# A change to a kernel

A Trainium2 kernel in Tile for eight cores. Each change is traced through the code before it is run; then its result is given, and at the end why.

## The inputs

From the reference program:

~~~python
kernel_name = 'mk_adj_resnorm_d1_adj_r2_b74223'
_drawn_inputs = setup_float32
def setup_float32(seed: int=0):
    np.random.seed(seed)
    _w = jnp.asarray
    def _rec_inputs():
        import jax
        import jax.numpy as jnp
        _gk = jax.random.key(0)
        x = -0.000125 + 0.9999 * jax.random.normal(jax.random.fold_in(_gk, 1), (16, 512, 512), jnp.float32)
        _a = jax.random.bernoulli(jax.random.fold_in(_gk, 2), 0.0078125, (16, 512, 512))
        _a = jnp.logical_or(_a, jnp.swapaxes(_a, -1, -2))
        _a = jnp.logical_or(_a, jnp.eye(512, dtype=bool))
        _af = _a.astype(jnp.float32)
        _af = _af * jax.random.uniform(jax.random.fold_in(_gk, 3), (16, 512, 512), jnp.float32, 0.05, 0.999994)
        adj = _af
        return (x, adj)
    x, adj = _rec_inputs()
    def _L0_gnn_setup():
        import jax, jax.numpy as jnp
        import numpy as np
        B, N, H, E = (64, 256, 512, 4)
        BN_EPS = 1e-05
        key = jax.random.key(0)
        ks = jax.random.split(key, 6)
        x = jax.random.normal(ks[0], (B, N, H), dtype=jnp.float32)
        adj = jax.random.uniform(ks[1], (B, N, N), dtype=jnp.float32)
        stdv = 1.0 / np.sqrt(H)
        expert_w = jax.random.uniform(ks[2], (E, H, H), minval=-stdv, maxval=stdv, dtype=jnp.float32)
        r_std = 1.0 / np.sqrt(H)
        router_w = jax.random.uniform(ks[3], (H, E), minval=-r_std, maxval=r_std, dtype=jnp.float32)
        router_b = jax.random.uniform(ks[4], (E,), minval=-r_std, maxval=r_std, dtype=jnp.float32)
        bn_gamma = jnp.ones((E, H), dtype=jnp.float32)
        bn_beta = jnp.zeros((E, H), dtype=jnp.float32)
        return {'x': x, 'adj': adj, 'router_w': router_w, 'router_b': router_b, 'expert_w': expert_w, 'bn_gamma': bn_gamma, 'bn_beta': bn_beta}
    _L0_gnn_all = _L0_gnn_setup()
    _L0_gnn_in = {k: v for k, v in _L0_gnn_all.items() if k in ('router_w', 'router_b', 'expert_w', 'bn_gamma', 'bn_beta')}
    del _L0_gnn_all
    return {'x': x, 'adj': adj, 'L0_gnn_router_w': _L0_gnn_in['router_w'], 'L0_gnn_router_b': _L0_gnn_in['router_b'], 'L0_gnn_expert_w': _L0_gnn_in['expert_w'], 'L0_gnn_bn_gamma': _L0_gnn_in['bn_gamma'], 'L0_gnn_bn_beta': _L0_gnn_in['bn_beta']}
def setup_float32(seed=0):
    import zlib
    import numpy as np
    out = dict(_drawn_inputs(seed))
    spreads = {'L0_gnn_bn_gamma': (1.0, 0.2), 'L0_gnn_bn_beta': (0.0, 0.1)}
    factors = {}
    for name, (base, spread) in spreads.items():
        noise = np.random.default_rng([zlib.crc32(name.encode()), seed]).standard_normal(out[name].shape)
        drawn = base * np.exp(spread * noise) if base else spread * noise
        out[name] = jnp.asarray(drawn.astype(out[name].dtype))
    for name, factor in factors.items():
        out[name] = (out[name] * factor).astype(out[name].dtype)
    return out
def setup_inputs():
    return {k: jnp.asarray(v).astype(jnp.bfloat16) for k, v in setup_float32(0).items()}
~~~

## The kernel

This version passes the check below.

~~~python
import contextlib
import numpy as np
from concourse import bass, mybir
from concourse.libnrt import PhysicalAddress, get_dma_mask_from_physical, logical_to_physical_core_id
BF = mybir.dt.bfloat16
F32 = mybir.dt.float32
U32 = mybir.dt.uint32
AF = mybir.ActivationFunctionType
ALU = mybir.AluOpType
AX = mybir.AxisListType
ET = mybir.EngineType
EPS = 1e-5
MSGS = [(0, 0, 1), (0, 1, 1), (0, 2, 1), (0, 3, 1), (1, 0, 2), (1, 2, 2)]
NMSG = len(MSGS)
NEAR, FAR = (1, 4, 5), (2, 3, 6, 7)
SEMS = [(0, (r,)) for r in NEAR + FAR] + [(1, NEAR)] + [(1, (r,)) for r in FAR] + [(i, g) for i in range(2, NMSG) for g in (NEAR, FAR)]
NSEM = 3 + len(SEMS)
SPLIT = ((0, 0), (0, 1))
WARM = (512, 512, 512, 256)
LAST = ((0, 192), (192, 384), (384, 512))
ROWS = 7 + len(LAST)
ACT_KC = 3
SUB_KC = (0, 1, 2)
def _sem(i, r):
    return 3 + next(k for k, (m, g) in enumerate(SEMS) if m == i and r in g)
def input_shard_spec():
    s = (("core_a", "core_b", "hbm"), None, None)
    return {"x": s, "adj": s}
def _consts():
    c = np.zeros((128, 160), np.float32)
    c[:, 0:128] = np.eye(128, dtype=np.float32)
    for p in range(128):
        row = min(p % ROWS, 7)
        for j in range(2):
            c[p, 128 + j * 4 + row % 4] = 1.0
        c[p, 144] = row // 4
        c[p, 145:149] = range(4)
    return c
def kernel(tc, ins, outs):
    nc = tc.nc
    out = outs[0]
    x_d, adj_d = ins["x"], ins["adj"]
    rw_d, rb_d = ins["L0_gnn_router_w"], ins["L0_gnn_router_b"]
    w_d, gam_d, bet_d = ins["L0_gnn_expert_w"], ins["L0_gnn_bn_gamma"], ins["L0_gnn_bn_beta"]
    cst_d = nc.inline_tensor(_consts(), name="gnn_consts")
    out_v = out.rearrange("b (p t) k -> p b t k", t=4)
    x_v = x_d.rearrange("b (p t) h -> b p t h", t=4)
    adj_v = adj_d.rearrange("b (p t) m -> b p t m", t=4)
    w_v = w_d.rearrange("e (c p) k -> p e c k", p=128)
    with contextlib.ExitStack() as es:
        sb = es.enter_context(tc.sbuf_pool(name="sb", bufs=1))
        ps_mm = es.enter_context(tc.psum_pool(name="psmm", bufs=6))
        ps_s = es.enter_context(tc.psum_pool(name="pss", bufs=2))
        def T(shape, dt, name):
            return sb.tile(shape, dt, name=name)
        adj = [T([128, 4, 512], BF, f"adj{b}") for b in range(2)]
        x = [T([128, 4, 512], BF, f"x{b}") for b in range(2)]
        adjT = [T([128, 4, 512], BF, f"adjT{b}") for b in range(2)]
        PT = [T([128, 4, 512], BF, f"PT{b}") for b in range(2)]
        W = [T([128, 4, 512], BF, f"W{b}") for b in range(2)]
        oT = [T([128, 4, 512], BF, "oT0")]
        yT = [T([128, 4, 512], BF, f"yT{b}") for b in range(2)]
        yo = [T([128, n, 512], BF, f"yo{i}") for i, (_, _, n) in enumerate(MSGS)]
        rx = [[T([128, n, 512], BF, f"rx{r}_{i}") for i, (_, _, n) in enumerate(MSGS)] for r in range(1, 8)]
        cst = T([128, 160], F32, "cst")
        ident = cst[:, 0:128]
        identb = T([128, 128], BF, "identb")
        onesb = T([128, 512], BF, "onesb")
        ones = T([128, 128], F32, "ones")
        eps = T([128, 1], F32, "eps")
        warm = T([128, 1], F32, "warm")
        rw = T([128, 4, 4], BF, "rw")
        rwf = T([128, 4, 4], F32, "rwf")
        prod = [T([128, 5, 4], F32, f"prod{b}") for b in range(2)]
        rb = T([1, 4], BF, "rb")
        gb = T([128, 2, 4, 4], BF, "gb")
        gbs = T([128, 2, 2, 4, 4], F32, "gbs")
        gbT = T([128, 2, 2, 4], F32, "gbT")
        s8 = [T([128, 8], F32, f"s8_{b}") for b in range(2)]
        mx8 = [T([128, 8], F32, f"mx8_{b}") for b in range(2)]
        idx8 = [T([128, 8], U32, f"idx8_{b}") for b in range(2)]
        idf = T([128, 2], F32, "idf")
        idd = T([ROWS, 1], F32, "idd")
        oh = T([128, 2, 4], F32, "oh")
        pts = [T([128, 4], F32, f"pts{b}") for b in range(2)]
        ptb = [T([128, 4, 2], BF, f"ptb{b}") for b in range(2)]
        st1 = T([128, ROWS], F32, "st1")
        st2 = T([128, ROWS], F32, "st2")
        pay0 = T([ROWS, 1], F32, "pay0")
        pay1 = T([ROWS, 128], F32, "pay1")
        pay2 = T([ROWS, 128], F32, "pay2")
        recv0 = T([8 * ROWS, 1], F32, "recv0")
        recv1 = T([8 * ROWS, 128], F32, "recv1")
        recv2 = T([8 * ROWS, 128], F32, "recv2")
        sel = T([8 * ROWS, 2, 4], BF, "sel")
        sels = T([8 * ROWS, 2, 4], F32, "sels")
        cnt = T([128, 2], F32, "cnt")
        rc = T([128, 2], F32, "rc")
        mean = T([128, 2, 4], F32, "mean")
        m2 = T([128, 2, 4], F32, "m2")
        rs = T([128, 2, 4], F32, "rs")
        betb = T([128, 2, 4], BF, "betb")
        nbeta = T([128, 2, 4], F32, "nbeta")
        junk = T([128, 512], BF, "junk")
        oG = [T([128, 4, 512], BF, f"oG{b}") for b in range(2)]
        nmg = T([128, 2, 4], F32, "nmg")
        shared = [recv0[:], recv1[:], recv2[:]] + [t[:] for r in rx for t in r]
        with tc.collective(replica_groups=[list(range(8))], shared_outs=shared, sems=NSEM + 1) as cc:
            with tc.manual_schedule(engines={ET.PE, ET.DVE, ET.Activation}):
                for t in range(4):
                    nc.sync.dma_start(out=adj[0][:, t:t + 1, :], in_=adj_v[0, :, t:t + 1, :])
                for s0, ns in ((0, 1), (1, 1), (2, 2)):
                    nc.sync.dma_start(out=x[0][:, s0:s0 + ns, :], in_=x_v[0, :, s0:s0 + ns, :])
                nc.sync.dma_start(out=rb[:], in_=rb_d[:].unsqueeze(0))
                nc.sync.dma_start(out=rw[:], in_=rw_d.rearrange("(c p) e -> p c e", p=128))
                nc.sync.dma_start(out=adj[1][:], in_=adj_v[1])
                nc.sync.dma_start(out=x[1][:], in_=x_v[1])
                for g, src in enumerate((gam_d, bet_d)):
                    nc.sync.dma_start(out=gb[:, g, :, :], in_=src.rearrange("e (c p) -> p e c", p=128))
                nc.gpsimd.memset(identb[:], 0.0)
                nc.gpsimd.affine_select(out=identb[:], in_=identb[:], compare_op=ALU.not_equal, fill=1.0, base=0, pattern=[[-1, 128]], channel_multiplier=1)
                nc.gpsimd.dma_start(out=cst[:], in_=cst_d[:, :])
                nc.vector.memset(onesb[:], 1.0)
                nc.vector.memset(eps[:], EPS)
                nc.vector.memset(ones[:], 1.0)
                nc.vector.memset(st1[:, 8:ROWS], 0.0)
                for b in range(2):
                    nc.vector.memset(s8[b][:], -3.0e38)
                    nc.vector.memset(prod[b][:, 4, :], 0.0)
                nc.scalar.activation(warm[:], eps[:], AF.Abs_reciprocal_sqrt)
                wps = ps_s.tile([128, 512], F32, name="wps", tag="s")
                for n in WARM:
                    nc.tensor.matmul(wps[:, 0:n], lhsT=onesb[:, 0:128], rhs=onesb[:, 0:n], start=True, stop=True)
                def transposes(b):
                    for t in range(4):
                        pt = ps_mm.tile([128, 4, 128], BF, name="pt", tag="mm")
                        for s in range(4):
                            nc.tensor.transpose(pt[:, s, :], adj[b][:, t, s:512:4], identb[:])
                        if b == 1 and t == 0:
                            route(0)
                        if t % 2 == 1:
                            nc.vector.tensor_copy(adjT[b][:, :, t * 128:(t + 1) * 128], pt[:])
                        else:
                            nc.scalar.copy(adjT[b][:, :, t * 128:(t + 1) * 128], pt[:])
                def colsum(b):
                    cs = ps_s.tile([128, 4], F32, name="cs", tag="s")
                    for hc in range(4):
                        for s in range(4):
                            nc.tensor.matmul(cs[:, hc:hc + 1], lhsT=x[b][:, s, hc * 128:(hc + 1) * 128], rhs=onesb[:, 0:1], start=(s == 0), stop=(s == 3))
                    nc.vector.tensor_tensor(prod[b][:, 0:4, :], rwf[:], cs[:].unsqueeze(2).broadcast_to([128, 4, 4]), op=ALU.mult)
                def route(b):
                    sc = ps_s.tile([128, 20], F32, name="sc", tag="s")
                    nc.tensor.matmul(sc[:], lhsT=ones[:], rhs=prod[b][:].rearrange("p c e -> p (c e)"), start=True, stop=True)
                    nc.vector.tensor_reduce(s8[b][:, 0:4], sc[:].rearrange("p (c e) -> p e c", c=5), axis=AX.X, op=ALU.add)
                    nc.vector.max(mx8[b][:], s8[b][:])
                    nc.vector.max_index(idx8[b][:], mx8[b][:], s8[b][:])
                    e = nc.sync.value_load(idx8[b][0:1, 0:1], min_val=0, max_val=3)
                    nc.sync.dma_start(out=W[b][:], in_=w_v[:, bass.ds(e, 1), :, :].rearrange("p o c k -> p (o c) k"))
                    nc.vector.tensor_copy(idf[:, b:b + 1], idx8[b][:, 0:1])
                def pmm(b, ps, hc, s):
                    nc.tensor.matmul(ps[:], lhsT=x[b][:, s, hc * 128:(hc + 1) * 128], rhs=adjT[b][:, s, :], start=(s == 0), stop=(s == 3))
                def evac_p(b, hc, ps):
                    if hc % 2 == 0:
                        nc.vector.tensor_scalar(PT[b][:, hc, :], ps[:], 1.0, 0.0, op0=ALU.mult, op1=ALU.add, accum_out=pts[b][:, hc:hc + 1])
                    else:
                        nc.scalar.activation(PT[b][:, hc, :], ps[:], AF.Identity, accum_out=pts[b][:, hc:hc + 1])
                def split_sums(b):
                    nc.vector.tensor_copy(ptb[b][:, :, 0], pts[b][:])
                    nc.vector.tensor_tensor(ptb[b][:, :, 1], pts[b][:], ptb[b][:, :, 0], op=ALU.subtract)
                def out_sums(b):
                    sm = ps_s.tile([128, 4, 2], F32, name="sm", tag="s")
                    for kc in range(4):
                        for hc in range(4):
                            nc.tensor.matmul(sm[:, kc, :], lhsT=W[b][:, hc, kc * 128:(kc + 1) * 128], rhs=ptb[b][:, hc, :], start=(hc == 0), stop=(hc == 3))
                    nc.vector.tensor_reduce(st1[:, 4 * b:4 * b + 4], sm[:], axis=AX.X, op=ALU.add)
                def square(ps, row, n0, n1):
                    nc.scalar.activation(junk[:, n0:n1], ps[:], AF.Square, accum_out=st2[:, row:row + 1])
                def omm(b, kc, n0, n1, row=None, sq=True):
                    row = 4 * b + kc if row is None else row
                    ps = ps_mm.tile([128, n1 - n0], F32, name="mm", tag="mm")
                    for hc in range(4):
                        nc.tensor.matmul(ps[:], lhsT=W[b][:, hc, kc * 128:(kc + 1) * 128], rhs=PT[b][:, hc, n0:n1], start=(hc == 0), stop=(hc == 3))
                    if sq:
                        square(ps, row, n0, n1)
                    return ps
                def centred(b, kc, n0, n1, src, eng=None):
                    (eng or nc.vector).tensor_scalar(oG[b][:, kc, n0:n1], src[:], mean[:, b, kc:kc + 1], gbT[:, 0, b, kc:kc + 1], op0=ALU.subtract, op1=ALU.mult)
                transposes(0)
                nc.vector.tensor_scalar(rwf[:], rw[:], 1.0 / 512.0, None, op0=ALU.mult)
                for b in range(2):
                    nc.vector.tensor_copy(prod[b][0:1, 4, :], rb[:])
                p0 = [ps_mm.tile([128, 512], F32, name="mm", tag="mm") for _ in range(4)]
                for n0 in (0, 256):
                    for s in range(2):
                        for hc in range(4):
                            nc.tensor.matmul(p0[hc][:, n0:n0 + 256], lhsT=x[0][:, s, hc * 128:(hc + 1) * 128], rhs=adjT[0][:, s, n0:n0 + 256], start=(s == 0 and n0 == 0), stop=False)
                for hc in range(4):
                    for s in range(2, 4):
                        pmm(0, p0[hc], hc, s)
                    if hc == 1:
                        colsum(0)
                    if hc == 2:
                        transposes(1)
                    evac_p(0, hc, p0[hc])
                colsum(1)
                for hc in range(4):
                    ps = ps_mm.tile([128, 512], F32, name="mm", tag="mm")
                    for s in range(4):
                        pmm(1, ps, hc, s)
                    if hc == 0:
                        route(1)
                    evac_p(1, hc, ps)
                nc.vector.tensor_tensor(oh[:], cst[:, 145:149].unsqueeze(1).broadcast_to([128, 2, 4]), idf[:].unsqueeze(2).broadcast_to([128, 2, 4]), op=ALU.is_equal)
                nc.vector.tensor_tensor(idd[:], idf[0:ROWS, 1:2], idf[0:ROWS, 0:1], op=ALU.subtract)
                nc.vector.scalar_tensor_tensor(pay0[:], idd[:], cst[0:ROWS, 144:145], idf[0:ROWS, 0:1], op0=ALU.mult, op1=ALU.add)
                inc = cc.remote_dma_broadcast_einops(recv0[:], pay0[:], remote_sem=cc.sems[0], local_sem=cc.sems[NSEM], repeat="R p c -> S (R p) c")
                cc.wait_inc(cc.sems[0], inc, acquire=[recv0[:]])
                for g in range(2):
                    nc.vector.tensor_tensor(gbs[:, g], gb[:, g].unsqueeze(1).broadcast_to([128, 2, 4, 4]), oh[:].unsqueeze(3).broadcast_to([128, 2, 4, 4]), op=ALU.mult)
                    nc.vector.tensor_reduce(gbT[:, g, :, :], gbs[:, g].rearrange("p j e c -> p j c e"), axis=AX.X, op=ALU.add)
                split_sums(1)
                def raw(kc):
                    ps = omm(0, kc, 0, 512, sq=False)
                    nc.vector.tensor_scalar(oT[0][:, kc, :], ps[:], 1.0, 0.0, op0=ALU.mult, op1=ALU.add, accum_out=st1[:, kc:kc + 1])
                    square(ps, kc, 0, 512)
                raw(0)
                nc.vector.scalar_tensor_tensor(sel[:], idf[0:8 * ROWS, :].unsqueeze(2).broadcast_to([8 * ROWS, 2, 4]), recv0[:], cst[0:8 * ROWS, 128:136].rearrange("p (j w) -> p j w", j=2), op0=ALU.is_equal, op1=ALU.mult)
                raw(1)
                nc.vector.tensor_copy(betb[:], gbT[:, 1, :, :])
                nc.vector.tensor_scalar(nbeta[:], gbT[:, 1, :, :], -1.0, None, op0=ALU.mult)
                raw(2)
                cps = ps_s.tile([128, 2], F32, name="cps", tag="s")
                nc.tensor.matmul(cps[:], lhsT=onesb[0:8 * ROWS, 0:128], rhs=sel[:, :, 0], start=True, stop=True)
                nc.vector.tensor_scalar(cnt[:], cps[:], 512.0, 1.0, op0=ALU.mult, op1=ALU.max)
                nc.vector.reciprocal(rc[:], cnt[:])
                nc.vector.tensor_tensor(sels[:], sel[:], rc[0:8 * ROWS, :].unsqueeze(2).broadcast_to([8 * ROWS, 2, 4]), op=ALU.mult)
                out_sums(1)
                raw(3)
                late = [(1, 0, 0, 512, omm(1, 0, 0, 512))]
                tp = ps_s.tile([ROWS, 128], F32, name="tp", tag="s")
                nc.tensor.transpose(tp[:], st1[:], ident)
                nc.vector.tensor_copy(pay1[:], tp[:])
                inc = cc.remote_dma_broadcast_einops(recv1[:], pay1[:], remote_sem=cc.sems[1], local_sem=cc.sems[NSEM], repeat="R p c -> S (R p) c")
                cc.wait_inc(cc.sems[1], inc, acquire=[recv1[:]])
                late.append((1, 1, 0, 512, omm(1, 1, 0, 512)))
                o12 = omm(1, 2, 0, 512)
                q1 = ps_s.tile([128, 2, 4], F32, name="q1", tag="s")
                nc.tensor.matmul(q1[:].rearrange("p j w -> p (j w)"), lhsT=recv1[:], rhs=sels[:].rearrange("p j w -> p (j w)"), start=True, stop=True)
                nc.vector.tensor_copy(mean[:], q1[:])
                nc.vector.scalar_tensor_tensor(m2[:], mean[:], -1.0, mean[:], op0=ALU.mult, op1=ALU.mult)
                nc.vector.scalar_tensor_tensor(nmg[:], mean[:], -1.0, gbT[:, 0, :, :], op0=ALU.mult, op1=ALU.mult)
                centred(0, 2, 0, 256, oT[0][:, 2, 0:256], nc.gpsimd)
                for a in late:
                    centred(*a)
                o13 = [omm(1, 3, n0, n1, 7 + i) for i, (n0, n1) in enumerate(LAST)]
                tiles = [(b, t) for b in range(2) for t in range(4)]
                z = {}
                def halves(ap):
                    return [ap.rearrange("p (c k) -> p c k", c=4)[:, 0:4:3, :], ap[:, 128:384].rearrange("p (c k) -> p c k", c=2)]
                def z_start(bt):
                    xt = x[bt[0]][:, bt[1], :]
                    if bt in SPLIT:
                        z[bt] = [ps_mm.tile([128, 2, 128], F32, name="mm", tag="mm") for _ in range(2)]
                        for zt, xh in zip(z[bt], halves(xt)):
                            nc.tensor.matmul(zt[:], lhsT=identb[:], rhs=xh, start=True, stop=False)
                    else:
                        z[bt] = [ps_mm.tile([128, 512], F32, name="mm", tag="mm")]
                        nc.tensor.matmul(z[bt][0][:], lhsT=identb[:], rhs=xt, start=True, stop=False)
                    for kc in SUB_KC:
                        nc.tensor.matmul(zs(bt, kc), lhsT=betb[:, bt[0], kc:kc + 1].broadcast_to([128, 128]), rhs=identb[:], start=False, stop=False)
                def zs(bt, kc):
                    if len(z[bt]) == 2:
                        return z[bt][kc in (1, 2)][:, kc // 2, :]
                    return z[bt][0][:, kc * 128:(kc + 1) * 128]
                tp2 = ps_s.tile([ROWS, 128], F32, name="tp2", tag="s")
                nc.tensor.transpose(tp2[:], st2[:], ident)
                z_start(tiles[0])
                nc.scalar.copy(pay2[:], tp2[:])
                inc = cc.remote_dma_broadcast_einops(recv2[:], pay2[:], remote_sem=cc.sems[2], local_sem=cc.sems[NSEM], repeat="R p c -> S (R p) c")
                cc.wait_inc(cc.sems[2], inc, acquire=[recv2[:]])
                cc.wait_inc(cc.sems[NSEM], 3 * nc.gpsimd.remote_dma_broadcast_local_sem_inc, acquire_for_writing=[pay0[:], pay1[:], pay2[:]], block_collective=True)
                for kc in (0, 3, 1):
                    centred(0, kc, 0, 512, oT[0][:, kc, :])
                centred(0, 2, 256, 512, oT[0][:, 2, 256:512])
                def centred_act(b, kc, n0, n1, src):
                    nc.scalar.activation(oG[b][:, kc, n0:n1], src[:], AF.Identity, bias=nmg[:, b, kc:kc + 1], scale=gbT[:, 0, b, kc:kc + 1])
                for (n0, n1), ps in zip(LAST, o13):
                    centred_act(1, 3, n0, n1, ps)
                q2 = ps_s.tile([128, 2, 4], F32, name="q2", tag="s")
                nc.tensor.matmul(q2[:].rearrange("p j w -> p (j w)"), lhsT=ident, rhs=m2[:].rearrange("p j w -> p (j w)"), start=True, stop=False)
                nc.tensor.matmul(q2[:].rearrange("p j w -> p (j w)"), lhsT=recv2[:], rhs=sels[:].rearrange("p j w -> p (j w)"), start=False, stop=True)
                nc.scalar.activation(rs[:], q2[:], AF.Abs_reciprocal_sqrt, bias=eps[:])
                z_start(tiles[1])
                z_start(tiles[2])
                def relu(b, n0, n1, kcs, eng=None):
                    for kc in kcs:
                        if kc == ACT_KC:
                            nc.scalar.activation(yT[b][:, kc, n0:n1], oG[b][:, kc, n0:n1], AF.Relu, bias=gbT[:, 1, b, kc:kc + 1], scale=rs[:, b, kc:kc + 1])
                        else:
                            (eng or nc.vector).tensor_scalar(yT[b][:, kc, n0:n1], oG[b][:, kc, n0:n1], rs[:, b, kc:kc + 1], nbeta[:, b, kc:kc + 1], op0=ALU.mult, op1=ALU.max)
                sm_ = {bt: [T([128, k], F32, f"{n}{bt[0]}{bt[1]}") for n, k in (("bs", 12), ("mv", 2), ("r", 1), ("nm", 1))] for bt in tiles}
                def tile_mm(bt):
                    b, t = bt
                    n = len(z[bt])
                    last = (3, 2) if n == 2 else (2,)
                    for kc in (0, 3, 1, 2):
                        nc.tensor.matmul(zs(bt, kc), lhsT=yT[b][:, kc, t * 128:(t + 1) * 128], rhs=identb[:], start=False, stop=(kc in last))
                def more(k):
                    z_start(tiles[k])
                def stats_part(bt, h):
                    bs = sm_[bt][0]
                    zt = z[bt][h]
                    nc.vector.bn_stats(bs[:, 6 * h:6 * h + 6], zt[:].rearrange("p c k -> p (c k)") if bt in SPLIT else zt[:])
                def stats_end(bt):
                    bs, mv, r_, nm = sm_[bt]
                    nc.vector.bn_aggr(mv[:], bs[:, 0:6 * len(z[bt])])
                    nc.scalar.activation(r_[:], mv[:, 1:2], AF.Abs_reciprocal_sqrt, bias=eps[:])
                def tile_out(bt):
                    bs, mv, r_, nm = sm_[bt]
                    i, u = next((i, bt[1] - t0) for i, (b, t0, n) in enumerate(MSGS) if b == bt[0] and t0 <= bt[1] < t0 + n)
                    nc.vector.scalar_tensor_tensor(nm[:], mv[:, 0:1], -1.0, r_[:], op0=ALU.mult, op1=ALU.mult)
                    if len(z[bt]) == 2:
                        ya, yb = halves(yo[i][:, u, :])
                        za, zb = z[bt]
                        nc.scalar.activation(ya, za[:], AF.Identity, bias=nm[:], scale=r_[:])
                        nc.vector.tensor_scalar(yb, zb[:], mv[:, 0:1], r_[:], op0=ALU.subtract, op1=ALU.mult)
                    else:
                        nc.scalar.activation(yo[i][:, u, :], z[bt][0][:], AF.Identity, bias=nm[:], scale=r_[:])
                relu(0, 0, 128, (3, 0, 1, 2))
                relu(0, 128, 256, (2,), nc.gpsimd)
                relu(0, 256, 512, (2,), nc.gpsimd)
                tile_mm((0, 0))
                relu(0, 128, 256, (3,))
                centred_act(1, 2, 0, 512, o12)
                stats_part((0, 0), 0)
                stats_part((0, 0), 1)
                stats_end((0, 0))
                relu(0, 128, 256, (0, 1))
                tile_mm((0, 1))
                tile_out((0, 0))
                relu(0, 256, 512, (3,))
                stats_part((0, 1), 0)
                stats_part((0, 1), 1)
                stats_end((0, 1))
                relu(0, 256, 512, (0, 1))
                tile_out((0, 1))
                z_start(tiles[3])
                tile_mm((0, 2))
                tile_mm((0, 3))
                z_start(tiles[4])
                z_start(tiles[5])
                stats_part((0, 2), 0)
                stats_end((0, 2))
                relu(1, 0, 512, (0,))
                tile_out((0, 2))
                z_start(tiles[6])
                stats_part((0, 3), 0)
                stats_end((0, 3))
                relu(1, 0, 512, (3, 1))
                tile_out((0, 3))
                z_start(tiles[7])
                relu(1, 0, 512, (2,))
                for t in range(4):
                    tile_mm((1, t))
                stats_part((1, 0), 0)
                stats_end((1, 0))
                for t in range(1, 4):
                    stats_part((1, t), 0)
                    stats_end((1, t))
                    tile_out((1, t - 1))
                tile_out((1, 3))
            def store(r, i, src, eng=nc.sync):
                b, t0, nt = MSGS[i]
                eng.dma_start(out=out_v[:, 2 * r + b, t0:t0 + nt, :], in_=src[:])
            for arm in tc.SwitchCoreId([ET.Pool, ET.SP]):
                rank = arm.logical % 8
                base = arm.logical - rank
                if rank == 0:
                    count = {r: get_dma_mask_from_physical(logical_to_physical_core_id(base + r, arm.node_id_4), arm.pa.phys).bit_count()
                             for r in range(1, 8)}
                    store(0, 0, yo[0])
                    for k, (i, group) in enumerate(SEMS):
                        eng = nc.gpsimd if group[0] in NEAR and (i, group[0]) != (0, 1) else nc.sync
                        if i > 0 and group == NEAR:
                            store(0, i, yo[i], nc.gpsimd)
                        cc.wait_inc(cc.sems[3 + k], sum(count[r] for r in group), acquire=[rx[r - 1][i][:] for r in group])
                        for r in group:
                            store(r, i, rx[r - 1][i], eng)
                else:
                    d = PhysicalAddress.from_phys(logical_to_physical_core_id(base, arm.node_id_4), node_id=arm.node_id_4)
                    mask = get_dma_mask_from_physical(arm.pa.phys, d.phys)
                    for i in range(NMSG):
                        cc.remote_dma(rx[rank - 1][i][:], yo[i][:], remote_sem=cc.sems[_sem(i, rank)],
                                      pid=d.pnc, routing_id=d.rid, dma_engine_mask=mask)
~~~

## The check

Each version is built for the chip and then run in the instruction-level simulator with its race detector on. The run must end, and the outputs must be finite and agree with the reference within bounds. A version can fail by a data race, a semaphore race, a deadlock, NaN or inf, wrong values, a read of memory that it has not written, or a refusal by the build. The simulator fills memory that was never written with NaN and refuses most reads of bytes that still belong to an earlier tile. Tile gives a tile its slot at its first write; tiles of one tag take their slots in the order in which the code first writes them, while other ready work may be reordered; a deadlock over slots is found when the kernel is built.

## Change 1, to the kernel above

~~~diff
--- before.py
+++ after.py
@@ -14,7 +14,7 @@
 NMSG = len(MSGS)
 NEAR, FAR = (1, 4, 5), (2, 3, 6, 7)
 SEMS = [(0, (r,)) for r in NEAR + FAR] + [(1, NEAR)] + [(1, (r,)) for r in FAR] + [(i, g) for i in range(2, NMSG) for g in (NEAR, FAR)]
-NSEM = 3 + len(SEMS)
+NSEM = 10
 SPLIT = ((0, 0), (0, 1))
 WARM = (512, 512, 512, 256)
 LAST = ((0, 192), (192, 384), (384, 512))
@@ -22,7 +22,7 @@
 ACT_KC = 3
 SUB_KC = (0, 1, 2)
 def _sem(i, r):
-    return 3 + next(k for k, (m, g) in enumerate(SEMS) if m == i and r in g)
+    return 2 + r
 def input_shard_spec():
     s = (("core_a", "core_b", "hbm"), None, None)
     return {"x": s, "adj": s}
@@ -383,7 +383,8 @@
                         eng = nc.gpsimd if group[0] in NEAR and (i, group[0]) != (0, 1) else nc.sync
                         if i > 0 and group == NEAR:
                             store(0, i, yo[i], nc.gpsimd)
-                        cc.wait_inc(cc.sems[3 + k], sum(count[r] for r in group), acquire=[rx[r - 1][i][:] for r in group])
+                        for r in group:
+                            cc.wait_inc(cc.sems[_sem(i, r)], count[r], acquire=[rx[r - 1][i][:]])
                         for r in group:
                             store(r, i, rx[r - 1][i], eng)
                 else:
~~~

### Trace

1. The diff, hunk by hunk.
 - `NSEM = 10` replaces `3 + len(SEMS)`. It sets the size `sems=NSEM + 1` and the index of the local semaphore `cc.sems[NSEM]`.
 - `_sem(i, r)` returns `2 + r`, so the message number `i` no longer selects a semaphore.
 - Rank 0 waits once per sender with `count[r]` on `cc.sems[_sem(i, r)]`, instead of once per group with the sum. No buffer, bank, tag or shape changes.

2. Index range. `SEMS` has 7 + 1 + 4 + 8 = 20 entries, so the old `NSEM` was 23. Now `cc.sems` has 11 entries, 0 to 10. The three broadcasts use 0, 1 and 2, senders 1 to 7 use 3 to 9, and the local semaphore is 10. Does any index collide or overrun? Rank 1 gives 3, rank 7 gives 9, and 10 is used only by `local_sem` and its one wait. No collision.

3. Totals. Each sender runs `for i in range(NMSG)` and sends six messages with the same `mask`, so semaphore `2 + r` receives six batches. `count[r]` is the `bit_count()` of a mask computed with the same physical endpoints, which is the number of engines carrying a message. On rank 0, sender 1 appears in entries (0,(1,)), (1,NEAR), (2,NEAR), and so on to (5,NEAR): six waits of `count[1]`. Sender 7 appears in (0,(7,)), (1,(7,)) and (2..5,FAR), also six. Supply equals demand, so no wait starves and the last trip closes. A hang on amounts does not arise.

4. Order of waits. For a given r the entries in `SEMS` run i = 0, 1, 2, 3, 4, 5, the same order as the sender's loop. The k-th wait is therefore meant for the k-th message. The message order agrees on both sides.

5. Can message i+1 satisfy the wait for message i? The sender's only statement is `cc.remote_dma(rx[rank - 1][i][:], yo[i][:], remote_sem=cc.sems[_sem(i, rank)], ... dma_engine_mask=mask)`. Between trip 0 and trip 1 it has no wait on the completion of message 0; it needs only `yo[1]`, written by `tile_out((0, 1))`. Rank 0 sends nothing back that would hold trip 1. So messages 0 and 1 can be in flight together, and both increment semaphore `2 + rank`.

6. What such a wait proves. The Trainium skill's page "DMA: Bandwidth & Descriptors" says that participating engines finish independently, each posting its own increment, and that two in-flight DMAs sharing a semaphore let a wait pass before the earlier one has fully landed, because early increments of the later fill the count. Take a mask of two engines, A and B, with `count[1]` = 2. A finishes message 0 and then message 1, giving value 2, while B has not landed its share of message 0. The wait for message 0 is met, `acquire=[rx[0][0][:]]` is granted, and `store(1, 0, rx[0][0], ...)` reads rows not yet landed.

7. Does a mask of one engine save it? With a single engine, the strongly ordered increment lands after every earlier write of that engine, so cumulative counts would be exact. The printed lines do not give the masks; `get_dma_mask_from_physical` is outside the file. Yet the kernel takes `bit_count()` per sender, which allows for several engines. Even the middle trips (i = 2 and 3) have no handshake, so the question recurs at every message but the last if any of the seven masks has more than one bit.

8. Does time separation close it? `yo[0]` to `yo[3]` are produced by consecutive `tile_out` calls with some compute between them. That makes the overlap unlikely but orders nothing; a detector working from happens-before edges sees two increments able to meet one wait. Before the change every pair of message and sender had a semaphore that no other message of that sender used, and a group wait demanded the full sum, so the ambiguity did not exist.

9. The other shared semaphore. `cc.sems[NSEM]` takes three broadcasts, but is waited on once with `3 * ...`, the whole total, so partial counts cannot pass it. The renumbering leaves it sound.

10. Stores. `eng` and the store loop are unchanged, and each `rx` tile is acquired by its own wait before its store. No operand becomes illegal, no SBUF grows, and fewer semaphores are requested.

11. Weighing. Indices, amounts and wait order agree, so hang and refusal are unlikely. The fault is the reuse of one semaphore by up to six unhandshaked messages of a sender, where increments from a later message can meet an earlier wait. A data race on `rx` would be its consequence, but the ambiguous wait comes first. The forecast is a semaphore race; the remaining doubt is the unseen masks and whether the detector treats one sender's messages as ordered.

Verdict before the run: it fails with a semaphore race (chance of passing: 17 in 100).

### Result

The version failed with a semaphore race.

~~~text
concourse.bass_interp.WorkerRaceCondition: Worker process crashed during simulation: 1 (exit code 1)
Worker 1 raised bass_rust.SemaphoreRace: SP (I-19180) waits for semaphore $104 collective_3_88 >= 16, which can be met by core 1 (I-840) (incremented it to 16) and also by core 1 (I-845) (incremented it to 96): on hardware the wait may pass after either.
~~~

## Trying a fix

Steps 5 and 6 found this. SP's wait for 16 is rank 0's `count[1]` for message 0; core 1's I-840 reaches 16, and I-845, likely message 5, reaches 6 * 16 = 96. One wait must count all six messages before any `rx` tile of that sender is read.

~~~diff
--- before.py
+++ after.py
@@ -384,6 +384,6 @@
                         if i > 0 and group == NEAR:
                             store(0, i, yo[i], nc.gpsimd)
-                        for r in group:
-                            cc.wait_inc(cc.sems[_sem(i, r)], count[r], acquire=[rx[r - 1][i][:]])
+                        for r in group if i == 0 else ():
+                            cc.wait_inc(cc.sems[_sem(i, r)], NMSG * count[r], acquire=[t[:] for t in rx[r - 1]])
                         for r in group:
                             store(r, i, rx[r - 1][i], eng)
~~~

The seven entries with `i == 0` name each sender once and come first, so every later store is covered. The total `NMSG * count[r]` leaves no uncounted increment, and one semaphore per sender stays. Senders need nothing from rank 0's stores, so the longer wait closes no cycle. For sender 1 both SP and Pool now wait on one semaphore, a small new risk. No space is added. Chance of passing: 90 in 100.

The patched version passed the check.

The run confirms that one wait for the six messages' total leaves no race; it was simulated, not run on a chip. The patch cures the fault but holds message 0's store until message 5 lands, giving up that overlap and the per-message waits. "One wait must count all six messages" is too strong: a semaphore per message also served. "a small new risk" is false: SP and Pool already waited on sender 1's semaphore.

## Why change 1 failed

For a wait for at least a count on a semaphore raised by remote messages, as here, an increment that the wait leaves out is safe only when it is ordered after the wait or after the increments that the wait counts. `return 2 + r` breaks this, because a sender's later messages add to the same semaphore and nothing orders them in either way.

The send loop had no handshake before the change either. There `_sem` found its semaphore by `m == i and r in g`, and the wait took `sum(count[r] for r in group)`, so no increment on it was left out.

A chip could be harmed too, though that was not run: a count of 16 likely means 16 engines, and early completions of a later message could stand in for a missing share of message 0.

The trace in hindsight. The forecast was right. Step 5 decided it: the sender has no wait between its messages that shows an earlier one landed or rank 0's wait met, so nothing orders a later increment against the first wait. The partial fill of step 6 is the harm on a chip; the message reports only the missing order. The totals of step 3 hold, and the patched version, which waits for the whole of each, ends. Steps 7 and 11 left open the masks, which are not printed; the 16 per message makes several engines likely, and nothing is ordered across engines. The result also settles the other doubt in step 11: from send order alone the detector does not take a sender's later increments as ordered after its earlier ones, nor after the receiver's wait.

To carry over. When semaphores are merged so that several remote messages of one sender share one, check that something holds each later message back until the receiver's earlier wait is met or until the increments which that wait counts have all been made, or that one wait counts them all; matching totals and send order do not suffice.
